# A change to a kernel

A Trainium2 kernel in Tile for eight cores. Each change is traced through the code before it is run; then its result is given, and at the end why.

## The inputs

From the reference program:

~~~python
kernel_name = 'mk_adaln_d1_jaxref_r8_0d9c51'
~~~

The reference program's inputs, by name, type and shape, before any split over the cores:

~~~text
L0_attn_x: bfloat16 [2, 1024, 256]
L0_attn_Wq: bfloat16 [256, 256]
L0_attn_bq: bfloat16 [256]
L0_attn_Wk: bfloat16 [256, 256]
L0_attn_bk: bfloat16 [256]
L0_attn_Wv: bfloat16 [256, 256]
L0_attn_bv: bfloat16 [256]
L0_attn_Wo: bfloat16 [256, 256]
L0_attn_bo: bfloat16 [256]
L0_ffn_gate_w: bfloat16 [32, 256]
L0_ffn_w1: bfloat16 [32, 256, 176]
L0_ffn_w2: bfloat16 [32, 176, 256]
L0_ffn_w3: bfloat16 [32, 256, 176]
L0_ffn_sw1: bfloat16 [256, 352]
L0_ffn_sw2: bfloat16 [352, 256]
L0_ffn_sw3: bfloat16 [256, 352]
L0_c: bfloat16 [2, 256]
L0_wmod: bfloat16 [256, 1536]
~~~

## The kernel

This version passes the check below.

~~~python
import numpy as np
import concourse.bass as bass
import concourse.tile as tile
from concourse import mybir
import ml_dtypes
BF = mybir.dt.bfloat16
F32 = mybir.dt.float32
ACTF = mybir.ActivationFunctionType
ALU = mybir.AluOpType
AX = mybir.AxisListType
GROUPS = [list(range(8))]
NE = 32
NI = 176
CAP = 256.0
TINY = float(np.finfo(np.float32).tiny)
def input_shard_spec():
    ax = ("core_a", "core_b", "hbm")
    return {
        "L0_attn_x": (None, ax, None),
        "L0_attn_Wq": (None, ax),
        "L0_attn_Wk": (None, ax),
        "L0_attn_Wv": (None, ax),
        "L0_attn_bq": (ax,),
        "L0_attn_bk": (ax,),
        "L0_ffn_w1": (ax, None, None),
        "L0_ffn_w3": (ax, None, None),
    }
def _tables():
    bf = ml_dtypes.bfloat16
    ratio = np.float32(2.0 ** (-8.0 / 16))
    slopes = (ratio ** np.arange(1, 17, dtype=np.float32)).astype(np.float32)
    dist = np.arange(1 - 1024, 1, dtype=np.float32)
    auxr = np.zeros((8, 7, 1024), np.float32)
    for g in range(8):
        auxr[g, 0] = 1.0
        for h in range(2):
            v = (np.float32(4.0) * slopes[2 * g + h] * dist).astype(np.float32)
            hi = v.astype(bf).astype(np.float32)
            r = v - hi
            mid = r.astype(bf).astype(np.float32)
            lo = r - mid
            auxr[g, 1 + 3 * h] = hi
            auxr[g, 2 + 3 * h] = mid
            auxr[g, 3 + 3 * h] = lo
    auxl = np.zeros((7, 128), np.float32)
    for h in range(2):
        q0, k0 = 32 * h, 64 + 32 * h
        auxl[0, q0 + 16:q0 + 19] = 1.0
        auxl[0, k0 + 19:k0 + 22] = 1.0
        auxl[1 + 3 * h, q0 + 19] = -1.0
        for i in range(3):
            auxl[1 + 3 * h + i, k0 + 16 + i] = 1.0
    cw = np.zeros((8, 2, 16), np.float32)
    for p in range(8):
        cw[p, 0, 0:8] = np.arange(8) < p
        cw[p, 1, 0:8] = 1.0
        cw[p, 1, 8:16] = np.arange(8) < p
    ident = np.eye(128, dtype=np.float32)
    neg = -30000.0
    mkk = np.tril(np.full((128, 128), neg, np.float32), -1)
    tri = np.triu(np.ones((128, 128), np.float32), 1)
    ones = np.ones((128, 128), np.float32)
    sel = np.zeros((128, 128), np.float32)
    for h in range(2):
        sel[32 * h:32 * h + 16, h] = 1.0
        sel[64 + 32 * h:64 + 32 * h + 16, 2 + h] = 1.0
    grp = np.arange(1024) // 16
    crow = np.stack([np.where(grp[None] < np.arange(64)[:, None], np.float32(-32768.0), np.float32(0)),
                     (grp[None] == np.arange(64)[:, None]).astype(np.float32)])
    mats = np.stack([ident, mkk, ones, tri, sel, mkk.T], axis=1)
    cw = np.ascontiguousarray(np.broadcast_to(cw[:, None], (8, 128, 2, 16)))
    return auxr.astype(bf), auxl.astype(bf), cw, mats.astype(bf), crow.astype(bf)
def kernel(tc, ins, outs):
    nc = tc.nc
    x = ins["L0_attn_x"]
    out = outs[0]
    auxr_np, auxl_np, cw_np, mats_np, crow_np = _tables()
    auxr_d = nc.inline_tensor(auxr_np, name="auxrtab")
    auxl_d = nc.inline_tensor(auxl_np, name="auxltab")
    cw_d = nc.inline_tensor(cw_np, name="cwtab")
    negi_d = nc.inline_tensor(np.ascontiguousarray(np.broadcast_to(-np.arange(1, 33, dtype=np.float32), (128, 32))), name="negitab")
    crow_d = nc.inline_tensor(crow_np, name="crowtab")
    mats_d = nc.inline_tensor(mats_np, name="matstab")
    from contextlib import ExitStack
    with ExitStack() as st:
        sb = st.enter_context(tc.sbuf_pool(name="sb", bufs=1))
        wk = st.enter_context(tc.sbuf_pool(name="wk", bufs=2))
        ps = st.enter_context(tc.psum_pool(name="ps", bufs=1))
        BANK = 2048
        def big(name):
            return ps.tile([128, 1024], F32, name=name, tag="S", bufs=3, offset=0)
        def bank(name, tag, k, bufs=1, dt=F32):
            return ps.tile([128, 512 if dt == F32 else 1024], dt, name=name, tag=tag, bufs=bufs, offset=k * BANK)
        def coll(dst, src, **kw):
            with tc.collective(replica_groups=GROUPS, shared_outs=[dst], sems=1) as cc:
                (r,) = cc.sems
                inc = cc.remote_dma_broadcast_einops(dst, src, remote_sem=r, **kw)
                cc.wait_inc(r, inc, acquire=[dst])
        wz = sb.tile([128, 512], BF, name="wz")
        nc.vector.memset(wz[:], 0.0)
        xo = sb.tile([128, 2, 256], BF, name="xo")
        nc.sync.dma_start(out=xo[:], in_=x.rearrange("b p d -> p b d"))
        c2 = sb.tile([2, 256], BF, name="c2")
        nc.scalar.dma_start(out=c2[:], in_=ins["L0_c"][:, :])
        mats = sb.tile([128, 6, 128], BF, name="mats")
        nc.sync.dma_start(out=mats[:], in_=mats_d[:, :, :])
        ident, mkk, ones, tri, sel, mkq = [mats[:, i, :] for i in range(6)]
        wmod = sb.tile([128, 2, 1536], BF, name="wmod")
        wmsrc = ins["L0_wmod"].rearrange("(j p) m -> p j m", p=128)
        nc.sync.dma_start(out=wmod[:, :, 0:512], in_=wmsrc[:, :, 0:512])
        auxl = sb.tile([128, 128], BF, name="auxl")
        nc.vector.memset(auxl[:], 0.0)
        brow = sb.tile([1, 2, 32], BF, name="brow")
        wqkv = sb.tile([128, 3, 2, 32], BF, name="wqkv")
        for i, n in enumerate(["Wq", "Wk", "Wv"]):
            nc.sync.dma_start(out=wqkv[:, i], in_=ins["L0_attn_" + n].rearrange("(j p) m -> p j m", p=128))
        for i, n in enumerate(["bq", "bk"]):
            nc.sync.dma_start(out=brow[:, i, :], in_=ins["L0_attn_" + n].rearrange("(o m) -> o m", o=1))
        w13m = sb.tile([128, 2, 4, 2, NI], BF, name="w13m")
        w13src = [ins["L0_ffn_" + n].rearrange("e (p j) i -> p e j i", j=2) for n in ["w1", "w3"]]
        qT = [sb.tile([128, 1024], BF, name="qT%d" % b) for b in range(2)]
        kz = [sb.tile([128, 2, 1024], BF, name="kz%d" % b) for b in range(2)]
        nc.sync.dma_start(out=qT[0][64:128, :], in_=crow_d[0])
        for h in range(2):
            nc.sync.dma_start(out=kz[0][64:128, h, :], in_=crow_d[1])
        pid = nc.sync.partition_id()
        auxr = sb.tile([128, 1024], BF, name="auxr")
        nc.vector.memset(auxr[:], 0.0)
        nc.sync.dma_start(out=auxr[0:7, :], in_=auxr_d[bass.ds(pid, 1), :, :].rearrange("g p t -> p (g t)"))
        wo = sb.tile([128, 2, 256], BF, name="wo")
        bvc = sb.tile([128, 2], BF, name="bvc")
        bor = sb.tile([1, 256], BF, name="bor")
        gw = sb.tile([32, 256], BF, name="gw")
        cwt = sb.tile([128, 2, 16], F32, name="cwt")
        negi = sb.tile([128, 32], F32, name="negi")
        nc.sync.dma_start(out=wo[:], in_=ins["L0_attn_Wo"].rearrange("(j p) m -> p j m", p=128))
        nc.sync.dma_start(out=wmod[:, :, 512:768], in_=wmsrc[:, :, 512:768])
        def load_mod(_):
            return [nc.sync.dma_start(out=wmod[:, :, 768:1536], in_=wmsrc[:, :, 768:1536])]
        def load_small(_):
            return [
                nc.sync.dma_start(out=w13m[:, 1], in_=w13src[1]),
                nc.sync.dma_start(out=bvc[:], in_=ins["L0_attn_bv"].rearrange("(j p) -> p j", p=128)),
                nc.sync.dma_start(out=bor[:], in_=ins["L0_attn_bo"].rearrange("(o m) -> o m", o=1)),
                nc.sync.dma_start(out=gw[:], in_=ins["L0_ffn_gate_w"][:, :]),
                nc.sync.dma_start(out=cwt[:], in_=cw_d[bass.ds(pid, 1), :, :, :].rearrange("g p a k -> p (g a) k")),
                nc.sync.dma_start(out=negi[:], in_=negi_d[:, :]),
            ]
        w13 = [sb.tile([128, 4, 8, 352], BF, name="w13q%d" % q) for q in range(2)]
        w13o = [sb.tile([128, 4, 352], BF, name="w13o%d" % q) for q in range(2)]
        w2s = sb.tile([128, 47, 256], BF, name="w2s")
        sw13 = sb.tile([128, 2, 2, 352], BF, name="sw13")
        w2flat = ins["L0_ffn_w2"].rearrange("e i d -> (e i) d").rearrange("(p c) d -> p c d", c=44)
        def load_sw13(_):
            return [nc.sync.dma_start(out=sw13[:, wi], in_=ins["L0_ffn_" + n].rearrange("(p j) i -> p j i", j=2))
                    for wi, n in enumerate(["sw1", "sw3"])]
        def load_sw2(_):
            return [
                nc.sync.dma_start(out=w2s[:, 44:46, :], in_=ins["L0_ffn_sw2"][0:256, :].rearrange("(c p) d -> p c d", p=128)),
                nc.sync.dma_start(out=w2s[0:96, 46, :], in_=ins["L0_ffn_sw2"][256:352, :])]
        def load_w2(q):
            cs = [(0, 12), (12, 28), (28, 44)]
            return [nc.sync.dma_start(out=w2s[:, c0:c1, :], in_=w2flat[:, c0:c1, :]) for c0, c1 in cs]
        def own_w13(q, wi, copy):
            for j in range(2):
                copy(out=w13o[q][:, 2 * wi + j, :].rearrange("p (e k c) -> p e k c", e=4, k=4),
                     in_=w13m[:, wi, :, j, :].rearrange("p e (k c) -> p e k c", k=4)[:, :, :, 22 * q:22 * q + 22])
        def send_w13(q, wi, n=1):
            coll(w13[q][:, 2 * wi:2 * wi + 2 * n], w13o[q][:, 2 * wi:2 * wi + 2 * n], repeat="R p a f -> S p a R f")
        mrk = sb.tile([1, 8], BF, name="mrk")
        def gated(slot, src, loads):
            m = nc.gpsimd.tensor_copy(out=mrk[:, slot:slot + 1], in_=src)
            for fn, i in loads:
                for d in fn(i):
                    tc.add_manual_dep(d.ins, m.ins.name, mybir.DependencyInfo(mybir.DependencyClass.Sync, mybir.DependencyReason.DATA), reason="weights behind the exchange")
        done = {}
        heap = []
        def start(t, gen):
            heap.append([t, len(heap), gen])
        def run():
            waiting = []
            now = 0.0
            while heap or waiting:
                assert heap, [w[0] for w in waiting]
                heap.sort(key=lambda e: (e[0], e[1]))
                t, i, gen = heap.pop(0)
                now = max(now, t)
                try:
                    r = next(gen)
                except StopIteration:
                    r = None
                if isinstance(r, str):
                    if r in done:
                        heap.append([now, i, gen])
                    else:
                        waiting.append((r, i, gen))
                elif r is not None:
                    heap.append([now + r, i, gen])
                for w in [w for w in waiting if w[0] in done]:
                    waiting.remove(w)
                    heap.append([now, w[1], w[2]])
        def half(name, dt=F32):
            t = bank(name, "m", 7)
            return t[:] if dt == F32 else t[:].bitcast(dt)
        def front(name, dt=F32):
            t = big(name)
            return t[:, 0:512] if dt == F32 else t[:, 0:512].bitcast(dt)
        st.enter_context(tc.manual_schedule())
        junk = sb.tile([1, 8], F32, name="junk")
        nc.vector.memset(junk[:], 0.0)
        nc.scalar.activation(junk[:], junk[:], ACTF.Tanh)
        mhalf = sb.tile([128, 8], F32, name="mhalf")
        nc.vector.memset(mhalf[:], -0.5)
        wqp = sb.tile([128, 2, 128], BF, name="wqp")
        nc.vector.memset(wqp[:], 0.0)
        vau = []
        for b in range(2):
            v = sb.tile([128, 8, 2, 17], BF, name="vau%d" % b)
            nc.vector.memset(v[:], 1.0)
            vau.append(v)
        nc.gpsimd.memset(kz[0][0:64], 0.0)
        th = sb.tile([2, 256], F32, name="th")
        nc.scalar.dma_start(out=auxl[0:7, :], in_=auxl_d[:, :])
        nc.scalar.activation(th[:], c2[:], ACTF.Tanh, scale=0.5)
        nc.scalar.dma_start(out=w13m[:, 0], in_=w13src[0])
        sc = sb.tile([2, 256], BF, name="sc")
        def rstd(dst, var):
            nc.vector.tensor_scalar_add(out=dst, in0=var, scalar1=1e-5)
            nc.gpsimd.tensor_tensor(out=dst, in0=dst, in1=mhalf[:, 0:dst.shape[1]], op=ALU.pow)
        def warm(n):
            pw = front("pw")
            for i in range(n):
                nc.tensor.matmul(pw, lhsT=wz[:, 0:128], rhs=wz[:], start=True, stop=True)
        stt = sb.tile([128, 2, 6], F32, name="stt")
        mv = sb.tile([128, 2, 2], F32, name="mv")
        rs = sb.tile([128, 2], F32, name="rs")
        for b in range(2):
            nc.vector.bn_stats(out=stt[:, b, :], in_=xo[:, b, :])
        for b in range(2):
            nc.vector.bn_aggr(out=mv[:, b, :], in_=stt[:, b, :])
        rstd(rs[:], mv[:, :, 1])
        nc.gpsimd.memset(kz[1][0:64], 0.0)
        nc.vector.scalar_tensor_tensor(out=th[:], in0=th[:], scalar=1.0, in1=c2[:], op0=ALU.add, op1=ALU.mult)
        nc.vector.tensor_scalar_mul(out=sc[:], in0=th[:], scalar1=0.5)
        warm(7)
        ptp = front("ptp", BF)
        for j in range(2):
            nc.tensor.transpose(ptp[:, 4 * j:4 * j + 2], sc[:, j * 128:(j + 1) * 128], ident[0:2, 0:2])
        scT = sb.tile([128, 2, 2], BF, name="scT")
        nc.vector.tensor_copy(out=scT[:], in_=ptp[:, 0:8].rearrange("p (j k) -> p j k", j=2)[:, :, 0:2])
        xn = sb.tile([128, 2, 256], BF, name="xn")
        for b in range(2):
            nc.vector.tensor_scalar(out=xn[:, b, :], in0=xo[:, b, :], scalar1=mv[:, b, 0:1], scalar2=rs[:, b:b + 1], op0=ALU.subtract, op1=ALU.mult)
        pm1 = front("pm1")
        for k in range(4):
            for j in range(2):
                nc.tensor.matmul(pm1[:, 2 * k:2 * k + 2], lhsT=wmod[:, j, k * 128:(k + 1) * 128], rhs=scT[:, j, :], start=j == 0, stop=j == 1)
        sac = sb.tile([128, 2, 2], F32, name="sac")
        cac = sb.tile([128, 2, 2], F32, name="cac")
        pm1v = pm1[:, 0:8].rearrange("p (k j r) -> p k j r", k=2, j=2)
        nc.vector.tensor_copy(out=sac[:], in_=pm1v[:, 0])
        nc.vector.tensor_scalar_add(out=cac[:], in0=pm1v[:, 1], scalar1=1.0)
        scB = sb.tile([128, 2, 2, 128], BF, name="scB")
        for j in range(2):
            nc.gpsimd.tensor_copy(out=scB[:, j], in_=scT[:, j, :].unsqueeze(2).to_broadcast([128, 2, 128]))
        hTall = []
        for b in range(2):
            pt = front("pt", BF)
            hTo = sb.tile([128, 2, 128], BF, name="hTo%d" % b)
            for j in range(2):
                nc.tensor.transpose(pt[:, j * 128:(j + 1) * 128], xn[:, b, j * 128:(j + 1) * 128], ident)
            for j in range(2):
                if b == 0:
                    nc.vector.tensor_scalar(out=hTo[:, j, :], in0=pt[:, j * 128:(j + 1) * 128], scalar1=cac[:, j, b:b + 1], scalar2=sac[:, j, b:b + 1], op0=ALU.mult, op1=ALU.add)
                else:
                    nc.scalar.activation(hTo[:, j, :], pt[:, j * 128:(j + 1) * 128], ACTF.Identity, scale=cac[:, j, b:b + 1], bias=sac[:, j, b:b + 1])
            ha = sb.tile([128, 8, 256], BF, name="hTall%d" % b)
            hTall.append((ha, hTo))
        def gather_h(b):
            ha, hTo = hTall[b]
            coll(ha[:], hTo[:].rearrange("p j t -> p (j t)"), repeat="R p f -> S p R f")
        gather_h(0)
        gated(3, hTall[1][1][0:1, 0, 0:1], [(load_small, 0)])
        own_w13(0, 0, nc.gpsimd.tensor_copy)
        gather_h(1)
        own_w13(0, 1, nc.gpsimd.tensor_copy)
        send_w13(0, 0, 2)
        warm(6)
        for i in range(2):
            nc.vector.tensor_copy(
                out=wqp[:, :, 64 * i:64 * i + 64].rearrange("p j (h r) -> p j h r", h=2)[:, :, :, 0:16],
                in_=wqkv[:, i].rearrange("p j (h r) -> p j h r", h=2))
            nc.vector.tensor_copy(
                out=auxl[0:1, 64 * i:64 * i + 64].rearrange("p (h r) -> p h r", h=2)[:, :, 0:16],
                in_=brow[:, i, :].rearrange("p (h r) -> p h r", h=2))
        nc.vector.tensor_copy(out=qT[1][64:128, :], in_=qT[0][64:128, :])
        nc.vector.tensor_copy(out=kz[1][64:128], in_=kz[0][64:128])
        auxt = sb.tile([128, 1024], BF, name="auxt")
        for hf in range(2):
            cs = slice(hf * 512, hf * 512 + 512)
            paux = big("paux")
            nc.tensor.matmul(paux[:, 0:512], lhsT=auxl[:, :], rhs=auxr[:, cs], start=True, stop=True)
            nc.scalar.copy(auxt[:, cs], paux[:, 0:512])
        gab = sb.tile([128, 2, 2, 256], F32, name="gab")
        sbc = sb.tile([128, 2, 2], F32, name="sbc")
        cbc = sb.tile([128, 2, 2], F32, name="cbc")
        gT = sb.tile([128, 2, 32], BF, name="gT")
        bvf = sb.tile([128, 2], F32, name="bvf")
        gs = sb.tile([128, 2, 256], F32, name="gs")
        g2 = sb.tile([128, 2, 256], F32, name="g2")
        def gains(gi, off):
            pg = half("pg")
            for b in range(2):
                for j in range(2):
                    nc.tensor.matmul(pg[:, b * 256:(b + 1) * 256], lhsT=scB[:, j, b], rhs=wmod[:, j, off:off + 256], start=j == 0, stop=j == 1)
            pgv = pg.rearrange("p (b d) -> p b d", b=2)
            if gi == 0:
                nc.vector.tensor_scalar_mul(out=g2[:], in0=pgv, scalar1=2.0)
                yield 1.0
            else:
                nc.vector.tensor_scalar_mul(out=g2[:], in0=pgv, scalar1=2.0)
                yield 1.0
            nc.vector.tensor_scalar(out=gs[:], in0=g2[:], scalar1=0.0, scalar2=-0.5, op0=ALU.is_ge, op1=ALU.add)
            yield 1.0 + 0.6 * gi
            nc.vector.scalar_tensor_tensor(out=g2[:], in0=g2[:], scalar=-1.0, in1=g2[:], op0=ALU.mult, op1=ALU.max)
            yield 1.0 + 0.6 * gi
            nc.vector.scalar_tensor_tensor(out=gab[:, gi], in0=g2[:], scalar=0.5, in1=gs[:], op0=ALU.max, op1=ALU.mult)
            done["gains%d" % gi] = 1
        def mod2():
            nc.vector.tensor_copy(out=bvf[:], in_=bvc[:])
            done["bvf"] = 1
            pgt = half("pgt", BF)
            for j in range(2):
                nc.tensor.transpose(pgt[:, j * 32:(j + 1) * 32], gw[:, :].rearrange("e (q j) -> e j q", j=2)[:, j, :], ident[0:32, 0:32])
            nc.vector.tensor_copy(out=gT[:], in_=pgt[:, 0:64].rearrange("p (j e) -> p j e", j=2))
            yield 0.7
            yield from gains(0, 512)
        def mod2b():
            yield "ctx0"
            yield 4.6
            pm2 = half("pm2")
            for k, off in enumerate([768, 1024]):
                for jd in range(2):
                    for j in range(2):
                        nc.tensor.matmul(pm2[:, (2 * k + jd) * 2:(2 * k + jd) * 2 + 2],
                                         lhsT=wmod[:, j, off:off + 256].rearrange("p (q j) -> p j q", j=2)[:, jd, :],
                                         rhs=scT[:, j, :], start=j == 0, stop=j == 1)
            pm2v = pm2[:, 0:8].rearrange("p (k j r) -> p k j r", k=2, j=2)
            nc.vector.tensor_copy(out=sbc[:], in_=pm2v[:, 0])
            nc.vector.tensor_scalar_add(out=cbc[:], in0=pm2v[:, 1], scalar1=1.0)
            done["mod2"] = 1
        def mod3():
            yield "cna0"
            yield 0.5
            yield from gains(1, 1280)
        ENG = [mybir.EngineType.PE, mybir.EngineType.Activation, mybir.EngineType.DVE]
        qk1 = sb.tile([128, 1024], BF, name="qk1")
        kT = kz
        sq = [sb.tile([128, 1024], BF, name="sq%d" % b) for b in range(2)]
        oks = sb.tile([1, 2], F32, name="oks")
        okb = sb.tile([1, 1], mybir.dt.int32, name="okb")
        def qkv(b):
            ha = hTall[b][0]
            pqks = []
            for hf in range(2):
                cs = slice(hf * 512, hf * 512 + 512)
                pqk = bank("pqk", "pctx", 6)[:] if hf != b else half("pqk") if b else front("pqk")
                if b == 0:
                    nc.tensor.matmul(pqk, lhsT=auxl[:, :], rhs=auxr[:, cs], start=True, stop=False)
                for j in range(2):
                    nc.tensor.matmul(pqk.rearrange("p (r t) -> p r t", r=4), lhsT=wqp[:, j, :],
                                     rhs=ha[:, 4 * hf:4 * hf + 4, j * 128:(j + 1) * 128], start=b == 1 and j == 0, stop=j == 1)
                if b == 0:
                    nc.vector.tensor_copy(out=qT[b][0:64, cs], in_=pqk[0:64, :])
                    nc.scalar.copy(kT[b][0:32, 0, cs], pqk[64:96, :])
                    pqks.append(pqk)
                else:
                    nc.vector.tensor_tensor(out=qk1[:, cs], in0=pqk, in1=auxt[:, cs], op=ALU.add)
                if b == 0:
                    yield 0.7
            done["qk%d" % b] = 1
            if b:
                nc.vector.tensor_copy(out=qT[1][0:64, :], in_=qk1[0:64, :])
            if b == 0:
                for hf in range(2):
                    cs = slice(hf * 512, hf * 512 + 512)
                    nc.vector.tensor_copy(out=kT[b][32:64, 1, cs], in_=pqks[hf][96:128, :])
            else:
                for h in range(2):
                    nc.gpsimd.tensor_copy(out=kT[b][32 * h:32 * h + 32, h, :], in_=qk1[64 + 32 * h:96 + 32 * h, :])
                yield "ok"
                yield 0.5
            pv = half("pv")
            for t in range(8):
                for j in range(2):
                    nc.tensor.matmul(pv[:, t * 32:(t + 1) * 32], lhsT=ha[:, t, j * 128:(j + 1) * 128], rhs=wqkv[:, 2, j], start=j == 0, stop=j == 1)
            nc.vector.tensor_copy(out=vau[b][:, :, :, 0:16], in_=pv[:, 0:256].rearrange("p (t h r) -> p t h r", t=8, h=2))
            done["qkv%d" % b] = 1
        def scores_ok():
            mx = sb.tile([128, 4], BF, name="mx")
            for b in range(2):
                yield "qkv0" if b == 0 else "qk1"
                if b:
                    nc.vector.tensor_tensor(out=sq[1][:], in0=qk1[:], in1=qk1[:], op=ALU.mult)
                else:
                    nc.vector.tensor_tensor(out=sq[0][0:64, :], in0=qT[0][0:64, :], in1=qT[0][0:64, :], op=ALU.mult)
                    for h in range(2):
                        kk = kz[0][32 * h:32 * h + 32, h, :]
                        nc.gpsimd.tensor_tensor(out=sq[0][64 + 32 * h:96 + 32 * h, :], in0=kk, in1=kk, op=ALU.mult)
                yield 2.3 if b == 0 else 0.8
                pn = half("pn")
                for t in range(8):
                    nc.tensor.matmul(pn[:, t * 4:t * 4 + 4], lhsT=sq[b][:, t * 128:(t + 1) * 128], rhs=sel[:, 0:4], start=True, stop=True)
                nc.vector.tensor_reduce(out=mx[:, 2 * b:2 * b + 2], in_=pn[:, 0:32].rearrange("p (t w h) -> p w t h", w=2, h=2), axis=AX.XY, op=ALU.max)
                done["pn%d" % b] = 1
            yield 0.8
            pn = half("pn")
            for w in range(4):
                nc.tensor.matmul(pn[0:1, w * 128:w * 128 + 128], lhsT=mx[:, w:w + 1], rhs=ident, start=True, stop=True)
            m1 = sb.tile([1, 4], F32, name="m1")
            nc.vector.tensor_reduce(out=m1[:], in_=pn[0:1, 0:512].rearrange("p (w t) -> p w t", w=4), axis=AX.X, op=ALU.max)
            m1v = m1[:].rearrange("p (b w) -> p b w", w=2)
            nc.vector.tensor_tensor(out=m1v[:, :, 0], in0=m1v[:, :, 0], in1=m1v[:, :, 1], op=ALU.mult)
            nc.vector.tensor_scalar(out=oks[:], in0=m1v[:, :, 0], scalar1=57600.0, scalar2=None, op0=ALU.is_le)
            nc.vector.tensor_tensor(out=okb[:], in0=oks[:, 0:1], in1=oks[:, 1:2], op=ALU.mult)
            done["ok"] = 1
        def true_max(b, sp):
            mcol = wk.tile([128, 8, 128], BF, name="mcol", bufs=1)
            nc.vector.memset(mcol[:], 0.0)
            for h in range(2):
                for qi in range(8):
                    n = (qi + 1) * 128
                    mf = wk.tile([128, 2], F32, name="mf")
                    for c0 in range(0, n, 512):
                        w = min(512, n - c0)
                        nc.tensor.matmul(sp[:, 0:w], lhsT=qT[b][:, qi * 128:(qi + 1) * 128], rhs=kT[b][:, h, c0:c0 + w], start=True, stop=True)
                        if c0 + w == n:
                            nc.vector.tensor_tensor(out=sp[:, w - 128:w], in0=sp[:, w - 128:w], in1=mkq, op=ALU.add)
                        nc.vector.tensor_reduce(out=mf[:, c0 // 512:c0 // 512 + 1], in_=sp[:, 0:w], axis=AX.X, op=ALU.max)
                    if n > 512:
                        nc.vector.tensor_tensor(out=mf[:, 0:1], in0=mf[:, 0:1], in1=mf[:, 1:2], op=ALU.max)
                    c = 32 * h + 20
                    nc.vector.tensor_copy(out=mcol[:, qi, c:c + 1], in_=mf[:, 0:1])
                    nc.vector.tensor_tensor(out=mcol[:, qi, c + 1:c + 2], in0=mf[:, 0:1], in1=mcol[:, qi, c:c + 1], op=ALU.subtract)
            for hf in range(2):
                for t in range(4):
                    nc.tensor.matmul(sp[:, t * 128:(t + 1) * 128], lhsT=mcol[:, 4 * hf + t, :], rhs=ident, start=True, stop=True)
                hs = slice(hf * 512, hf * 512 + 512)
                nc.vector.tensor_tensor(out=qT[b][:, hs], in0=qT[b][:, hs], in1=sp[:, 0:512], op=ALU.subtract)
        unsafe = sb.tile([128, 128], mybir.dt.int32, name="unsafe")
        ctxm = sb.tile([128, 8, 32], BF, name="ctxm")
        nc.gpsimd.memset(unsafe[:], 0)
        nc.gpsimd.memset(ctxm[:], 0.0)
        def attend_true_max(sp):
            true_max(0, sp)
            def scratch(p, c0, c1, dt=BF):
                v = w2s[0:p, c0:c1, :].rearrange("p a b -> p (a b)")
                return v if dt == BF else v.bitcast(dt)
            acc = scratch(32, 0, 16, F32).rearrange("p (h t) -> p h t", h=2)
            se = scratch(128, 16, 20, F32)
            eb = scratch(128, 20, 24, F32)
            px = scratch(128, 24, 26)
            cx = scratch(32, 26, 34).rearrange("p (h t) -> p h t", h=2)
            nc.vector.memset(acc, 0.0)
            nc.vector.memset(eb, float(np.exp(0.25)))
            nc.vector.memset(unsafe[:], 1)
            for h in range(2):
                for ki in range(8):
                    k0 = ki * 128
                    for q0 in range(k0, 1024, 512):
                        n = min(512, 1024 - q0)
                        nc.tensor.matmul(sp[:, 0:n], lhsT=kz[0][:, h, k0:k0 + 128], rhs=qT[0][:, q0:q0 + n], start=True, stop=True)
                        nc.vector.tensor_copy(out=se[:, 0:n], in_=sp[:, 0:n])
                        if q0 == k0:
                            nc.vector.tensor_tensor(out=se[:, 0:128], in0=se[:, 0:128], in1=mkk, op=ALU.add)
                        nc.gpsimd.tensor_tensor(out=px[:, 0:n], in0=eb[:, 0:n], in1=se[:, 0:n], op=ALU.pow)
                        nc.tensor.matmul(sp[0:17, 0:n], lhsT=vau[0][:, ki, h, :], rhs=px[:, 0:n], start=True, stop=True)
                        nc.vector.tensor_tensor(out=acc[0:17, h, q0:q0 + n], in0=acc[0:17, h, q0:q0 + n], in1=sp[0:17, 0:n], op=ALU.add)
            nc.vector.tensor_copy(out=cx, in_=acc)
            pcx = sp.bitcast(BF)[:, 0:512].rearrange("p (t h r) -> p t h r", t=8, h=2)
            for t in range(8):
                for h in range(2):
                    nc.tensor.transpose(pcx[:, t, h, :], cx[:, h, t * 128:(t + 1) * 128], ident[0:32, 0:32])
            rlf = sb.tile([128, 8, 2], F32, name="rlf")
            nc.vector.reciprocal(out=rlf[:], in_=pcx[:, :, :, 16])
            nc.vector.tensor_tensor(out=ctxm[:].rearrange("p t (h r) -> p t h r", h=2), in0=pcx[:, :, :, 0:16],
                                    in1=rlf[:].unsqueeze(3).to_broadcast([128, 8, 2, 16]), op=ALU.mult)
        ctxs = [sb.tile([128, 8, 32], BF, name="ctx%d" % b) for b in range(2)]
        COMBOS = [[(0, 0)], [(0, 1), (0, 7)], [(0, 2), (0, 6)], [(0, 3), (0, 5)], [(0, 4), (1, 4)],
                  [(1, 0)], [(1, 1), (1, 7)], [(1, 2), (1, 6)], [(1, 3), (1, 5)]]
        VALUES = [[(0, 0)], [(0, 1), (0, 7)], [(0, 2), (0, 6)], [(0, 3), (0, 5)], [(0, 4)],
                  [(1, 0), (1, 4)], [(1, 1), (1, 7)], [(1, 2), (1, 6)], [(1, 3), (1, 5)]]
        zero_reg = nc.gpsimd.to_reg(0.0)
        def attend(b):
            q, ctx = qT[b], ctxs[b]
            yield "qkv%d" % b
            if b:
                yield "ok"
                yield 1.1
                okr = nc.values_load(okb[0:1, 0:1], engines=[mybir.EngineType.PE, mybir.EngineType.DVE, mybir.EngineType.Pool])
                with tc.If(okr < 1):
                    tm = half("tm")
                    true_max(1, tm)
                    attend_true_max(tm)
                yield "exp0"
            pT = {}
            pcv = []
            def scores(ci):
                sp = big("sp")
                off = 0
                for h, ki in COMBOS[ci]:
                    n = 1024 - ki * 128
                    c0 = 0
                    while c0 < n:
                        w = min(n - c0, 512 - (off + c0) % 512)
                        nc.tensor.matmul(sp[:, off + c0:off + c0 + w], lhsT=kT[b][:, h, ki * 128:(ki + 1) * 128],
                                         rhs=q[:, ki * 128 + c0:ki * 128 + c0 + w], start=True, stop=True)
                        c0 += w
                    off += n
                p = wk.tile([128, 1024], BF, name="pT%d" % ci, tag="pT%d" % ci, bufs=1)
                nc.scalar.activation(p[:, 0:off], sp[:, 0:off], ACTF.Exp, scale=0.25)
                off = 0
                for h, ki in COMBOS[ci]:
                    nc.gpsimd.affine_select(out=p[:, off:off + 128], in_=p[:, off:off + 128], pattern=[[1, 128]], compare_op=ALU.is_ge,
                                            fill=zero_reg, base=0, channel_multiplier=-1)
                    pT[(h, ki)] = p[:, off:off + 1024 - ki * 128]
                    off += 1024 - ki * 128
            left = [[ki + 1 for ki in range(8)] for _ in range(2)]
            def values(h, ki):
                for qi in range(ki, 8):
                    left[h][qi] -= 1
                    nc.tensor.matmul(pcv[h][:, qi, :], lhsT=pT[(h, ki)][:, (qi - ki) * 128:(qi - ki + 1) * 128],
                                     rhs=vau[b][:, ki, h, :], start=False, stop=not any(map(sum, left)))
            LEAD = 4 if b else 5
            todo = list(VALUES)
            for ci in range(9):
                scores(ci)
                yield 0.92 if b or ci > 1 else 0.02
                if ci == LEAD:
                    yield "ctx0" if b else "qk1"
                    pctx = bank("pctx", "pctx", 6)
                    pcv += [pctx[:, 136 * h:136 * h + 136].rearrange("p (t r) -> p t r", t=8) for h in range(2)]
                    nc.tensor.matmul(pctx[:, 0:272], lhsT=wz[:, 0:128], rhs=wz[:, 0:272], start=True, stop=False)
                if ci >= LEAD:
                    for _ in range(2 if len(todo) > 12 - ci else 1):
                        for h, ki in todo.pop(0):
                            values(h, ki)
            done["exp%d" % b] = 1
            while todo:
                yield 0.4 if b else 0.8 if len(todo) > 1 else 0.4
                for h, ki in todo.pop(0):
                    values(h, ki)
            pv4 = pctx[:, 0:272].rearrange("p (h t r) -> p t h r", h=2, t=8)
            rl = wk.tile([128, 8, 2], F32, name="rl")
            nc.vector.reciprocal(out=rl[:], in_=pv4[:, :, :, 16])
            nc.vector.tensor_tensor(out=ctx[:].rearrange("p t (h r) -> p t h r", h=2), in0=pv4[:, :, :, 0:16],
                                    in1=rl[:].unsqueeze(3).to_broadcast([128, 8, 2, 16]), op=ALU.mult)
            if b == 0:
                i32 = mybir.dt.int32
                nc.vector.copy_predicated(out=ctx[:].rearrange("p t r -> p (t r)").bitcast(i32), mask=unsafe[:], data=ctxm[:].rearrange("p t r -> p (t r)").bitcast(i32))
            done["ctx%d" % b] = 1
        x1 = sb.tile([128, 2, 256], F32, name="x1")
        h2T = [sb.tile([128, 2, 128], BF, name="h2T%d" % b) for b in range(2)]
        wg = [sb.tile([128, 32], F32, name="wg%d" % b) for b in range(2)]
        wrep = [sb.tile([128, 128], BF, name="wrep%d" % b) for b in range(2)]
        cna = [sb.tile([128, 8, 32], BF, name="cna%d" % b) for b in range(2)]
        def mid(b):
            yield "ctx%d" % b
            if b:
                yield "cna0"
            cr = sb.tile([128, 8, 32], BF, name="cr%d" % b)
            coll(cr[:], ctxs[b][:], rearrange="R p S f -> S p R f")
            if b == 0:
                gated(0, hTall[1][0][0:1, 0, 0:1], [(load_mod, 0), (load_sw13, 0)])
                send_w13(1, 0, 2)
            else:
                gated(1, hTall[1][0][0:1, 0, 0:1], [(load_sw2, 0), (load_w2, 0)])
            yield 2.8 + 0.6 * b
            cT = sb.tile([128, 256], BF, name="cT%d" % b)
            yield "bvf"
            pct = half("pct", BF)
            for j in range(2):
                nc.tensor.transpose(pct[:, j * 128:(j + 1) * 128], cr[:, 4 * j:4 * j + 4, :].rearrange("p r f -> p (r f)"), ident)
            for j in range(2):
                nc.vector.tensor_scalar_add(out=cT[:, j * 128:(j + 1) * 128], in0=pct[:, j * 128:(j + 1) * 128], scalar1=bvf[:, j:j + 1])
            yield 0.7 + 1.9 * b
            yield "gains0"
            po = half("po")
            nc.tensor.matmul(po[:, 0:256], lhsT=ones[0:1, :], rhs=bor[:, :], start=True, stop=False)
            for j in range(2):
                nc.tensor.matmul(po[:, 0:256], lhsT=cT[:, j * 128:(j + 1) * 128], rhs=wo[:, j, :], start=False, stop=j == 1)
            xx = x1[:, b, :]
            nc.vector.tensor_tensor(out=xx, in0=po[:, 0:256], in1=gab[:, 0, b, :], op=ALU.mult)
            nc.vector.tensor_tensor(out=xx, in0=xx, in1=xo[:, b, :], op=ALU.add)
            stt = sb.tile([128, 6], F32, name="sttb%d" % b)
            mv = sb.tile([128, 2], F32, name="mvb%d" % b)
            rs = sb.tile([128, 1], F32, name="rsb%d" % b)
            nc.vector.bn_stats(out=stt[:], in_=xx)
            nc.vector.bn_aggr(out=mv[:], in_=stt[:])
            rstd(rs[:], mv[:, 1:2])
            done["stats%d" % b] = 1
            yield 1.9 + b
            yield "mod2"
            xn2 = sb.tile([128, 2, 128], BF, name="xn2%d" % b)
            nc.vector.tensor_scalar(out=xn2[:].rearrange("p j q -> p q j"), in0=xx, scalar1=mv[:, 0:1], scalar2=rs[:], op0=ALU.subtract, op1=ALU.mult)
            yield 1.3 + 0.3 * b
            pt2 = half("pt2", BF)
            for j in range(2):
                nc.tensor.transpose(pt2[:, j * 128:(j + 1) * 128], xn2[:, j, :], ident)
            for j in range(2):
                nc.vector.tensor_scalar(out=h2T[b][:, j, :], in0=pt2[:, j * 128:(j + 1) * 128],
                                        scalar1=cbc[:, j, b:b + 1], scalar2=sbc[:, j, b:b + 1], op0=ALU.mult, op1=ALU.add)
            done["h2T%d" % b] = 1
            yield 0.9 + 0.8 * b
            plg = half("plg")
            for j in range(2):
                nc.tensor.matmul(plg[:, 0:32], lhsT=h2T[b][:, j, :], rhs=gT[:, j, :], start=j == 0, stop=j == 1)
            ew = sb.tile([128, 32], F32, name="ew%d" % b)
            mk = sb.tile([128, 32], BF, name="mk%d" % b)
            m8 = sb.tile([128, 8], F32, name="m8%d" % b)
            nm = sb.tile([128, 1], F32, name="nm%d" % b)
            ssum = sb.tile([128, 1], F32, name="ssum%d" % b)
            key = sb.tile([128, 32], F32, name="key%d" % b)
            nc.vector.tensor_reduce(out=nm[:], in_=plg[:, 0:32], axis=AX.X, op=ALU.max, negate=True)
            nc.scalar.activation(ew[:], plg[:, 0:32], ACTF.Exp, bias=nm[:], accum_out=ssum[:])
            done["ew%d" % b] = 1
            yield 1.6 * b + 0.1
            nc.vector.reciprocal(out=ssum[:], in_=ssum[:])
            nc.vector.tensor_scalar(out=ew[:], in0=ew[:], scalar1=ssum[:], scalar2=None, op0=ALU.mult)
            nc.vector.scalar_tensor_tensor(out=key[:], in0=ew[:], scalar=TINY, in1=negi[:], op0=ALU.is_lt, op1=ALU.mult)
            nc.vector.tensor_tensor(out=key[:], in0=key[:], in1=ew[:], op=ALU.add)
            nc.vector.max(out=m8[:], in_=key[:])
            nc.vector.tensor_scalar(out=mk[:], in0=key[:], scalar1=m8[:, 5:6], scalar2=None, op0=ALU.is_ge)
            yield 1.6
            pcn = half("pcn")
            nc.tensor.matmul(pcn[:, 0:32], lhsT=ones, rhs=mk[:], start=True, stop=True)
            nc.tensor.matmul(pcn[:, 32:64], lhsT=tri, rhs=mk[:], start=True, stop=True)
            cnt = sb.tile([128, 32], BF, name="cnt%d" % b)
            bas = sb.tile([128, 32], F32, name="bas%d" % b)
            bas2 = sb.tile([128, 32], F32, name="basl%d" % b)
            nc.vector.tensor_copy(out=cnt[:], in_=pcn[:, 0:32])
            nc.vector.tensor_copy(out=bas2[:], in_=pcn[:, 32:64])
            coll(cna[b][:], cnt[:], repeat="R p f -> S p R f")
            done["cna%d" % b] = 1
            nc.vector.tensor_tensor(out=wg[b][:], in0=ew[:], in1=mk[:], op=ALU.mult)
            yield 1.3 + 0.3 * b
            tmpc = sb.tile([128, 32, 8 + 8 * b], F32, name="tmpc%d" % b)
            for bb in range(b + 1):
                nc.vector.tensor_tensor(out=tmpc[:, :, 8 * bb:8 * bb + 8], in0=cna[bb][:].rearrange("p r e -> p e r"),
                                        in1=cwt[:, b, 8 * bb:8 * bb + 8].unsqueeze(1).to_broadcast([128, 32, 8]), op=ALU.mult)
            yield 0.5
            nc.vector.tensor_reduce(out=bas[:], in_=tmpc[:], axis=AX.X, op=ALU.add)
            yield 0.5
            nc.vector.tensor_tensor(out=bas[:], in0=bas2[:], in1=bas[:], op=ALU.add)
            wgb = sb.tile([128, 32, 4], BF, name="wgb%d" % b)
            nc.vector.scalar_tensor_tensor(out=wgb[:], in0=bas[:].unsqueeze(2).to_broadcast([128, 32, 4]), scalar=CAP, in1=wg[b][:].unsqueeze(2).to_broadcast([128, 32, 4]), op0=ALU.is_lt, op1=ALU.mult)
            yield 1.0 - 0.4 * b
            pwr = half("pwr")
            nc.tensor.matmul(pwr[:, 0:128], lhsT=wgb[:].rearrange("p e k -> p (e k)"), rhs=ident, start=True, stop=True)
            nc.vector.tensor_copy(out=wrep[b][:], in_=pwr[:, 0:128])
            done["wg%d" % b] = 1
        every = sb.tile([128, 2, 8, 256], BF, name="every")
        def experts(b):
            yield "h2T%d" % b
            yield "moe0" if b else "ew0"
            yield "exp1"
            slots, hid = {}, {}
            st8 = {"n": 0}
            def lhs(wi, j, c):
                if c >= 44:
                    w = min(128, 352 - (c - 44) * 128)
                    return sw13[:, wi, j, (c - 44) * 128:(c - 44) * 128 + w], w
                return w13[c // 22][:, 2 * wi + j].rearrange("p r f -> p (r f)")[:, c % 22:2816:22], 128
            def chunks(g):
                return [44, 45, 46] if g == 0 else list(range(4 * g - 4, 4 * g))
            def l1(g):
                hh = big("hh")
                for wi in range(2):
                    for i, c in enumerate(chunks(g)):
                        for j in range(2):
                            lw, w = lhs(wi, j, c)
                            nc.tensor.matmul(hh[0:w, wi * 512 + i * 128:wi * 512 + (i + 1) * 128], lhsT=lw, rhs=h2T[b][:, j, :], start=j == 0, stop=j == 1)
                sl = wk.tile([128, 512], BF, name="silu", bufs=3)
                if g == 0:
                    nc.scalar.activation(sl[:, 0:256], hh[:, 0:256], ACTF.Silu)
                    nc.scalar.activation(sl[0:96, 256:384], hh[0:96, 256:384], ACTF.Silu)
                else:
                    nc.scalar.activation(sl[:], hh[:, 0:512], ACTF.Silu)
                slots[g] = (hh, sl)
            def gate(g):
                hh, sl = slots.pop(g)
                hw = wk.tile([128, 512], BF, name="hw", bufs=12)
                hid[g] = hw
                if g == 0:
                    nc.vector.tensor_tensor(out=hw[:, 0:256], in0=hh[:, 512:768], in1=sl[:, 0:256], op=ALU.mult)
                    nc.vector.tensor_tensor(out=hw[0:96, 256:384], in0=hh[0:96, 768:896], in1=sl[0:96, 256:384], op=ALU.mult)
                else:
                    nc.vector.tensor_tensor(out=hw[:], in0=hh[:, 512:1024], in1=sl[:], op=ALU.mult)
            def route(g):
                hv = hid[g][:].rearrange("p (c t) -> p c t", c=4)
                eng = nc.gpsimd if b == 0 and g % 2 else nc.vector
                eng.tensor_tensor(out=hv, in0=hv, in1=wrep[b][:].unsqueeze(1).to_broadcast([128, 4, 128]), op=ALU.mult)
            def l2(g):
                hw = hid.pop(g)
                for i, c in enumerate(chunks(g)):
                    w = 96 if c == 46 else 128
                    nc.tensor.matmul(y[:, 0:256], lhsT=hw[0:w, i * 128:(i + 1) * 128], rhs=w2s[0:w, c, :], start=st8["n"] == 0, stop=st8["n"] == 46)
                    st8["n"] += 1
            LAG = 6 if b else 9
            y = None
            known = False
            routed = 1
            for n in range(12 + LAG):
                if n < 12:
                    l1(n)
                if n >= LAG and not known:
                    yield "wg%d" % b
                    known = True
                if 0 < n < 13:
                    gate(n - 1)
                if known:
                    for _ in range(2):
                        if routed < min(n, 12):
                            route(routed)
                            routed += 1
                if n > LAG:
                    if y is None:
                        yield "y0" if b else "ctx1"
                        y = bank("y", "pctx", 6)
                    l2(n - LAG - 1)
                if n == 11:
                    done["moe%d" % b] = 1
                yield 1.58 if LAG < n < 12 else 1.1 if n < 12 else 0.6
            l2(11)
            assert st8["n"] == 47
            yield "gains1"
            yo = wk.tile([128, 256], F32, name="yo")
            ob = wk.tile([128, 256], BF, name="ob")
            nc.vector.tensor_tensor(out=yo[:], in0=y[:, 0:256], in1=gab[:, 1, b, :], op=ALU.mult)
            nc.vector.tensor_tensor(out=ob[:], in0=yo[:], in1=x1[:, b, :], op=ALU.add)
            done["y%d" % b] = 1
            coll(every[:, b], ob[:], repeat="R p f -> S p R f")
            ov = out[b].rearrange("(r p) d -> p r d", p=128)
            nc.sync.dma_start(out=ov[:, 0:4], in_=every[:, b, 0:4, :])
            (nc.scalar if b else nc.sync).dma_start(out=ov[:, 4:8], in_=every[:, b, 4:8, :])
        def w_first():
            yield "qkv0"
            yield 7.0
            for wi in range(2):
                own_w13(1, wi, nc.gpsimd.tensor_copy)
        start(18.4, qkv(0))
        start(20.3, attend(0))
        start(18.0, w_first())
        start(20.3, scores_ok())
        start(20.9, qkv(1))
        start(25.0, attend(1))
        start(28.2, mod2())
        start(28.6, mod2b())
        start(33.5, mod3())
        start(28.0, mid(0))
        start(30.0, mid(1))
        start(30.0, experts(0))
        start(30.0, experts(1))
        run()
~~~

## The check

Each version is built for the chip and then run in the instruction-level simulator with its race detector on. The run must end, and the outputs must be finite and agree with the reference within bounds. A version can fail by a data race, a semaphore race, a deadlock, NaN or inf, wrong values, a read of memory that it has not written, or a refusal by the build. The simulator fills memory that was never written with NaN and refuses most reads of bytes that still belong to an earlier tile. Tile gives a tile its slot at its first write; tiles of one tag take their slots in the order in which the code first writes them, while other ready work may be reordered; a deadlock over slots is found when the kernel is built.

## Change 1, to the kernel above

~~~diff
--- before.py
+++ after.py
@@ -102,6 +102,11 @@
         nc.sync.dma_start(out=xo[:], in_=x.rearrange("b p d -> p b d"))
         c2 = sb.tile([2, 256], BF, name="c2")
         nc.scalar.dma_start(out=c2[:], in_=ins["L0_c"][:, :])
+        qT = [sb.tile([128, 1024], BF, name="qT%d" % b) for b in range(2)]
+        kz = [sb.tile([128, 2, 1024], BF, name="kz%d" % b) for b in range(2)]
+        nc.scalar.dma_start(out=qT[0][64:128, :], in_=crow_d[0])
+        for h in range(2):
+            nc.scalar.dma_start(out=kz[0][64:128, h, :], in_=crow_d[1])
         mats = sb.tile([128, 6, 128], BF, name="mats")
         nc.sync.dma_start(out=mats[:], in_=mats_d[:, :, :])
         ident, mkk, ones, tri, sel, mkq = [mats[:, i, :] for i in range(6)]
@@ -118,11 +123,6 @@
             nc.sync.dma_start(out=brow[:, i, :], in_=ins["L0_attn_" + n].rearrange("(o m) -> o m", o=1))
         w13m = sb.tile([128, 2, 4, 2, NI], BF, name="w13m")
         w13src = [ins["L0_ffn_" + n].rearrange("e (p j) i -> p e j i", j=2) for n in ["w1", "w3"]]
-        qT = [sb.tile([128, 1024], BF, name="qT%d" % b) for b in range(2)]
-        kz = [sb.tile([128, 2, 1024], BF, name="kz%d" % b) for b in range(2)]
-        nc.sync.dma_start(out=qT[0][64:128, :], in_=crow_d[0])
-        for h in range(2):
-            nc.sync.dma_start(out=kz[0][64:128, h, :], in_=crow_d[1])
         pid = nc.sync.partition_id()
         auxr = sb.tile([128, 1024], BF, name="auxr")
         nc.vector.memset(auxr[:], 0.0)
@@ -379,8 +379,6 @@
                 if b == 0:
                     yield 0.7
             done["qk%d" % b] = 1
-            if b:
-                nc.vector.tensor_copy(out=qT[1][0:64, :], in_=qk1[0:64, :])
             if b == 0:
                 for hf in range(2):
                     cs = slice(hf * 512, hf * 512 + 512)
@@ -389,7 +387,7 @@
                 for h in range(2):
                     nc.gpsimd.tensor_copy(out=kT[b][32 * h:32 * h + 32, h, :], in_=qk1[64 + 32 * h:96 + 32 * h, :])
                 yield "ok"
-                yield 0.5
+                yield 1.4
             pv = half("pv")
             for t in range(8):
                 for j in range(2):
@@ -398,22 +396,22 @@
             done["qkv%d" % b] = 1
         def scores_ok():
             mx = sb.tile([128, 4], BF, name="mx")
+            yield "qkv0"
+            nc.vector.tensor_tensor(out=sq[0][0:64, :], in0=qT[0][0:64, :], in1=qT[0][0:64, :], op=ALU.mult)
+            yield "qk1"
+            nc.vector.tensor_tensor(out=sq[1][:], in0=qk1[:], in1=qk1[:], op=ALU.mult)
+            for h in range(2):
+                kk = kz[0][32 * h:32 * h + 32, h, :]
+                nc.vector.tensor_tensor(out=sq[0][64 + 32 * h:96 + 32 * h, :], in0=kk, in1=kk, op=ALU.mult)
+            nc.vector.tensor_copy(out=qT[1][0:64, :], in_=qk1[0:64, :])
+            yield 4.2
+            pn = half("pn")
+            pnv = pn[:, 0:64].rearrange("p (b w t h) -> p b w t h", b=2, w=2, t=8)
             for b in range(2):
-                yield "qkv0" if b == 0 else "qk1"
-                if b:
-                    nc.vector.tensor_tensor(out=sq[1][:], in0=qk1[:], in1=qk1[:], op=ALU.mult)
-                else:
-                    nc.vector.tensor_tensor(out=sq[0][0:64, :], in0=qT[0][0:64, :], in1=qT[0][0:64, :], op=ALU.mult)
-                    for h in range(2):
-                        kk = kz[0][32 * h:32 * h + 32, h, :]
-                        nc.gpsimd.tensor_tensor(out=sq[0][64 + 32 * h:96 + 32 * h, :], in0=kk, in1=kk, op=ALU.mult)
-                yield 2.3 if b == 0 else 0.8
-                pn = half("pn")
                 for t in range(8):
-                    nc.tensor.matmul(pn[:, t * 4:t * 4 + 4], lhsT=sq[b][:, t * 128:(t + 1) * 128], rhs=sel[:, 0:4], start=True, stop=True)
-                nc.vector.tensor_reduce(out=mx[:, 2 * b:2 * b + 2], in_=pn[:, 0:32].rearrange("p (t w h) -> p w t h", w=2, h=2), axis=AX.XY, op=ALU.max)
-                done["pn%d" % b] = 1
-            yield 0.8
+                    nc.tensor.matmul(pnv[:, b, :, t, :], lhsT=sq[b][:, t * 128:(t + 1) * 128], rhs=sel[:, 0:4], start=True, stop=True)
+            nc.vector.tensor_reduce(out=mx[:], in_=pn[:, 0:64].rearrange("p (k x) -> p k x", k=4), axis=AX.X, op=ALU.max)
+            yield 0.5
             pn = half("pn")
             for w in range(4):
                 nc.tensor.matmul(pn[0:1, w * 128:w * 128 + 128], lhsT=mx[:, w:w + 1], rhs=ident, start=True, stop=True)
@@ -496,7 +494,7 @@
             yield "qkv%d" % b
             if b:
                 yield "ok"
-                yield 1.1
+                yield 0.8
                 okr = nc.values_load(okb[0:1, 0:1], engines=[mybir.EngineType.PE, mybir.EngineType.DVE, mybir.EngineType.Pool])
                 with tc.If(okr < 1):
                     tm = half("tm")
@@ -745,7 +743,7 @@
             (nc.scalar if b else nc.sync).dma_start(out=ov[:, 4:8], in_=every[:, b, 4:8, :])
         def w_first():
             yield "qkv0"
-            yield 7.0
+            yield 12.0
             for wi in range(2):
                 own_w13(1, wi, nc.gpsimd.tensor_copy)
         start(18.4, qkv(0))
~~~

### Trace

1. The diff, hunk by hunk.
   - Hunks 1 and 2 move the allocation of `qT` and `kz` upward. The three `crow_d` loads into `qT[0][64:128]` and `kz[0][64:128]` move from the sync queue to the scalar queue.
   - Hunk 3 removes the `qT[1][0:64]` copy from `qkv(1)`.
   - Hunk 4 changes a delay in `qkv(1)` from 0.5 to 1.4.
   - Hunk 5 rewrites `scores_ok`. There is one `pn` (bank 7, tag "m") for both batches, with view `pnv`. The `kk` squares go to the vector engine, the `qT[1][0:64]` copy lands here, there is one reduce into `mx`, and the `pn%d` marks disappear.
   - Hunk 6 changes a delay in `attend(1)` from 1.1 to 0.8.
   - Hunk 7 changes the delay in `w_first` from 7.0 to 12.0. It touches `w13o[1]`, which `send_w13(1, 0, 2)` reads.

2. Moved loads. `crow_d` is defined before the pools, so the name exists. The shapes are [64,1024] on both sides and there is no transpose or cast. The Trainium skill's DMA page lists ACT as an HWDGE issuer for plain copies, so the queue is legal. Tile count and sizes are unchanged. Closed.

3. Does `qT[1][0:64]` have its writer before its first reader? The readers are `true_max(1, tm)` and `scores` in `attend(1)`. Both come after `yield "ok"`. `done["ok"]` is set at the end of `scores_ok`, after `nc.vector.tensor_copy(out=qT[1][0:64, :], in_=qk1[0:64, :])`. `qk1` is complete once `done["qk1"]` is set. Closed by the `yield "ok"`.

4. Squares on the vector engine. `kk` is `kz[0][32h:32h+32, h, :]`, and both inputs are the same view, so they start in one quadrant. The output starts at partition 64 or 96. Rows 0:32 of h=0 come from `nc.scalar.copy(kT[b][0:32, 0, cs], ...)`. Rows 32:64 of h=1 come from the `pqks[hf][96:128, :]` copies. Both precede `done["qkv0"]`. The two outputs together with `sq[0][0:64]` fill all 128 rows of `sq[0]`. Nothing rewrites `qT[0]` before "ok". Closed.

5. `pnv` indexing. The 64 columns split as b=2, w=2, t=8, h=2, with strides 32, 16, 2, 1.
   - `pnv[:, b, :, t, :]` is [128,2,2], four elements.
   - b=0, t=0 writes columns 0, 1, 16, 17. b=0, t=4 writes 8, 9, 24, 25. b=1, t=7 writes 46, 47, 62, 63. All 64 columns are covered once.
   - `sel[:, 0:4]` has columns q-h0, q-h1, k-h0, k-h1, which is (w,h), in the same order as the output.
   - The reduce over 16 elements gives `mx[:, 2b+w]`, as the later `m1v` pairing needs.
   - Each matmul has `start=True` and is complete alone. The skill's PSUM page says such a matmul clears bits but not data, so the earlier columns survive.
   - The output is 2x2 while the moving operand is 4 wide. The element counts agree. The Trainium skill does not say whether the builder wants equal ranks, so a small doubt stays open.

6. Bank 7 order. Could a "m" tile be held across a yield while another is first written? The first `pn` lives from the matmuls to the reduce with no yield between, and the second runs to `m1` with none. `pv` is also confined to one stretch. `tm` sits inside the `tc.If`. No hold crosses a yield, so no slot cycle arises. No `yield` names `pn0` or `pn1`, so removing those marks strands nobody.

7. Generator waits. `scores_ok` needs qkv0 and qk1. `qkv(1)` sets qk1 before it waits for "ok", and `attend(1)` needs qkv1, ok, exp0 and ctx0. There is no cycle, so the `assert heap` does not fire from this.

8. `w_first`. Is `own_w13(1, ...)` still emitted before `send_w13(1, 0, 2)`? The order comes from the clock in `run()`, because nothing in `mid(0)` yields on a mark set by `w_first`.
   - `qkv(0)` starts at 18.4 and yields 0.7 twice, so `done["qkv0"]` is set at 19.8.
   - `w_first` waits from 18.0, is re-queued at 19.8, then yields 12.0. Its copies are emitted at 31.8. With 7.0 they came at 26.8.

9. When does `mid(0)` emit the send? It waits for "ctx0". `attend(0)` starts at 20.3.
   - ci=0 at 20.30 and ci=1 at 20.32 each add 0.02. ci=2 is at 20.34, ci=3 at 21.26, ci=4 at 22.18, ci=5 at 23.10.
   - At 24.02 `yield "qk1"` passes, since `qkv(1)` set it at 20.9.
   - ci=5: 9 > 7, two popped, 7 left. ci=6, resumed at 24.94: 7 > 6, two popped, 5 left. ci=7 at 25.86: 5 > 5 is false, one popped, 4 left. ci=8 at 26.78: one popped, 3 left, and exp0 is set.
   - The tail yields 0.8, 0.8, 0.4: 27.58, 28.38, 28.78. `done["ctx0"]` is set at 28.78.
   - `mid(0)`, started at 28.0, resumes at 28.78 and in the same stretch runs `coll(cr...)`, `gated(0, ...)` and `send_w13(1, 0, 2)`.

10. So the send is traced at 28.78 and its source is written at 31.8. `send_w13` reads `w13o[1][:, 0:4]`, that is, the whole tile. The only writers of `w13o[1]` are the `own_w13(1, wi, ...)` calls in `w_first`, which is its only caller with q=1. Could Tile reorder the write first? It derives dependencies from traced order, so the later copy becomes a write after the read, never a source for it. At the read the tile has had no first write, and so not even a slot by a write. Under the old delay 26.8 < 28.78 held. Under the new one 31.8 > 28.78.

11. Remaining places. The delays 1.4 and 0.8 shift stretches already closed in steps 3 and 6, among others. `experts` reads `w13[1]` for odd blocks of 22 chunks, so it would consume what the early send delivered. If the run went on, NaN from unwritten SBUF would spread, but the read itself comes first.

12. Weighing. The certain fault on every schedule is the broadcast of `w13o[1]` before any write of it, fixed by the emission clock of `run()`. The rank question on `pnv` in step 5 is only possible. Whether the builder or the simulator reports the early read, its nature is a read of memory never written. The forecast is a failure by an unwritten read, with NaN in the outputs as the later symptom.

Verdict before the run: it reads memory that it has not written, or goes out of bounds (chance of passing: 4 in 100).

### Result

The version read memory that it had not written, or went out of bounds.

~~~text
concourse.bass_interp.WorkerFailure: Worker process crashed during simulation: 2 (exit code 1), 4 (exit code 1), 5 (exit code 1), 6 (exit code 1), 7 (exit code 1), 8 (exit code 1)
Worker 2 raised RuntimeError: Attempt to read data for sbuf tensor w13o1_146 (id: 29) accessed memory that's uninitialized
(The other workers' errors are in this exception's `raised`, and on stderr.)
~~~

## Trying a fix

Steps 8 to 10 found this. `sbuf tensor w13o1_146` in worker 2's line is `w13o[1]`. The raised delay `yield 12.0` in `w_first` sets it off. A repair by the delay alone must trace both `own_w13(1, wi, ...)` calls after 19.8 and before the send at 28.78. A delay of 8.5 does so, and still later than 7.0.

~~~diff
--- before.py
+++ after.py
@@ -744,5 +744,5 @@
         def w_first():
             yield "qkv0"
-            yield 12.0
+            yield 8.5
             for wi in range(2):
                 own_w13(1, wi, nc.gpsimd.tensor_copy)
~~~

The copies are now traced at 28.3 and fill `w13o[1]` before `send_w13(1, 0, 2)` at 28.78, so the broadcast gets a dependency on its writers. The margin is 0.48 and no count or space changes. `tc.If` stays at 27.8, still ahead of the `copy_predicated` at 28.78. The main remaining risk is the rest of change 1, chiefly the strided `pnv` output, which the first failure may have hidden, though the version did build. Chance of passing: 88 in 100.

The patched version passed the check.

The run confirms that with `yield 8.5` the writes of `w13o[1]` come before the broadcast and the rest of change 1 passes; it was not run on a chip. The patch cures the fault. It gives up 3.5 of the 5.0 by which change 1 had delayed the copies. The order still rests on a margin of 0.48 in the clock of `run()`. Another place to mend is `mid(0)`, where a mark set after the copies could be awaited before the send.

## Why change 1 failed

Tile takes dependencies from the order in which the code emits the accesses, and here `run()` sets that order by its clock. No `yield` makes `mid(0)` wait for the copies in `w_first`. Before the change only the delay protected these lines: `yield 7.0` put the copies at 26.8, ahead of the send.

A chip would be harmed (not run): `w13[1]` on every core would receive whatever bytes SBUF held, and `experts` multiplies by them.

The trace in hindsight. Steps 8 to 10 decided it, and they hold. The doubt in step 5, whether the builder accepts a 2x2 matmul output against a 4-wide moving operand, is settled: the failing version got into simulation, and the patched version keeps those lines and passes.

To carry over. When a delay changes in a generator that writes or reads a shared buffer, or in one whose marks it waits for, work out the emission time of the writer and of the reader in `run()`. If no `yield` mark makes the reader wait for the writer, the clock alone decides whether the write is emitted before the read.
